# A change to a kernel

A Trainium2 kernel in Tile for eight cores. Each change is traced through the code before it is run; then its result is given, and at the end why.

## The inputs

From the reference program:

~~~python
kernel_name = 'mk_macaron_d2_jaxref_r8_4c7148'
~~~

The reference program's inputs, by name, type and shape, before any split over the cores:

~~~text
L0_attn_x_bld: bfloat16 [8, 512, 128]
L0_attn_Wq: bfloat16 [128, 16, 64]
L0_attn_Wkv_down: bfloat16 [128, 32]
L0_attn_Wk_up: bfloat16 [32, 16, 64]
L0_attn_Wv_up: bfloat16 [32, 16, 64]
L0_attn_Wout: bfloat16 [16, 64, 128]
L0_ffn_W1: bfloat16 [128, 512]
L0_ffn_b1: bfloat16 [512]
L0_ffn_W2: bfloat16 [512, 128]
L0_ffn_b2: bfloat16 [128]
L1_attn_W_attn: bfloat16 [128, 384]
L1_attn_W_proj: bfloat16 [128, 128]
L1_ffn_w_gate: bfloat16 [352, 128]
L1_ffn_w_up: bfloat16 [352, 128]
L1_ffn_w_down: bfloat16 [128, 352]
~~~

## The kernel

This version passes the check below.

~~~python
import numpy as np
import concourse.bass as bass
from concourse import mybir
F32 = mybir.dt.float32
F32R = mybir.dt.float32r
BF = mybir.dt.bfloat16
F16 = mybir.dt.float16
I32 = mybir.dt.int32
ACT = mybir.ActivationFunctionType
ALU = mybir.AluOpType
X = mybir.AxisListType.X
def input_shard_spec():
    return {"L0_attn_x_bld": (("core_a", "core_b", "hbm"), None, None)}
def decay_blocks():
    dl = 241
    nums = np.linspace(0.0, 1.0, dl).astype(np.float32)
    dec = (1.0 - np.power(nums, np.float32(1.0 / np.e))).astype(np.float32)
    vals = np.concatenate([np.ones(15, np.float32), dec])
    k = np.arange(128)[:, None]
    q = np.arange(128)[None, :]
    out = np.zeros((128, 3, 128), np.float32)
    for d in range(3):
        dist = q - k + 128 * d
        out[:, d, :] = np.where(dist >= 0, vals[np.clip(dist, 0, 255)], 0.0)
    return out
THR = (72.0 / 128.0) ** 8
def run_streams(streams, cur, have, start, slots=2):
    n = len(streams)
    clock = list(start)
    need = [None] * n
    want = [False] * n
    held = [None] * n
    free = [(0.0, i) for i in range(slots)]
    alive = set(range(n))
    while alive:
        cand = [j for j in sorted(alive) if (need[j] is None or need[j] in have) and not (want[j] and not free)]
        j = min(cand, key=lambda i: (max(clock[i], min(free)[0]) if want[i] else clock[i], i))
        need[j] = None
        cur[0] = j
        val = None
        if want[j]:
            want[j] = False
            f = min(free)
            free.remove(f)
            held[j] = f[1]
            val = f[1]
            clock[j] = max(clock[j], f[0])
        try:
            r = streams[j].send(val)
        except StopIteration:
            alive.remove(j)
            continue
        if r == "lock":
            want[j] = True
        elif r == "unlock":
            free.append((clock[j], held[j]))
        elif isinstance(r, tuple):
            need[j] = r[1]
        else:
            clock[j] += r
def kernel(tc, ins, outs):
    nc = tc.nc
    out = outs[0]
    from contextlib import ExitStack
    with ExitStack() as es:
        cst = es.enter_context(tc.sbuf_pool(name="cst", bufs=1))
        wk = es.enter_context(tc.sbuf_pool(name="wk", bufs=1))
        wprep = es.enter_context(tc.sbuf_pool(name="wprep", bufs=1))
        big = es.enter_context(tc.sbuf_pool(name="big", bufs=2))
        big4 = es.enter_context(tc.sbuf_pool(name="big4", bufs=4))
        psS = es.enter_context(tc.psum_pool(name="psS", bufs=3))
        psA = es.enter_context(tc.psum_pool(name="psA", bufs=1))
        psM = es.enter_context(tc.psum_pool(name="psM", bufs=3))
        def mm(o, l, r, start, stop, skip=False):
            nc.tensor.matmul(o, lhsT=l, rhs=r, start=start, stop=stop, skip_group_check=skip)
        def mps(shape, dt=F32):
            return psM.tile(shape, dt, name="mps", tag="mps")
        def pps(shape, dt=F32):
            return psS.tile(shape, dt, name="S", tag="S")
        xin = cst.tile([128, 4, 128], BF, name="xin")
        nc.sync.dma_start(out=xin[:], in_=ins["L0_attn_x_bld"][0].rearrange("(j p) d -> p j d", p=128))
        wq = cst.tile([128, 1024], BF, name="wq")
        nc.scalar.dma_start(out=wq[:], in_=ins["L0_attn_Wq"].rearrange("d h k -> d (h k)"))
        wkv = cst.tile([32, 2, 1024], BF, name="wkv")
        nc.sync.dma_start(out=wkv[:, 0, :], in_=ins["L0_attn_Wk_up"].rearrange("c h k -> c (h k)"))
        wat = cst.tile([128, 384], BF, name="wat")
        nc.scalar.dma_start(out=wat[:], in_=ins["L1_attn_W_attn"][:, :])
        wd = cst.tile([128, 32], BF, name="wd")
        nc.sync.dma_start(out=wd[:], in_=ins["L0_attn_Wkv_down"][:, :])
        w1 = cst.tile([128, 512], BF, name="w1")
        nc.scalar.dma_start(out=w1[:], in_=ins["L0_ffn_W1"][:, :])
        b1 = cst.tile([1, 512], BF, name="b1")
        nc.sync.dma_start(out=b1[:], in_=ins["L0_ffn_b1"][None, :])
        b2 = cst.tile([1, 128], BF, name="b2")
        nc.sync.dma_start(out=b2[:], in_=ins["L0_ffn_b2"][None, :])
        w2 = cst.tile([128, 4, 128], BF, name="w2")
        nc.scalar.dma_start(out=w2[:], in_=ins["L0_ffn_W2"].rearrange("(t p) o -> p t o", p=128))
        nc.sync.dma_start(out=wkv[:, 1, :], in_=ins["L0_attn_Wv_up"].rearrange("c h k -> c (h k)"))
        wout = cst.tile([128, 8, 128], BF, name="wout")
        nc.scalar.dma_start(out=wout[:], in_=ins["L0_attn_Wout"].rearrange("(t h) k o -> (h k) t o", h=2))
        wgu = cst.tile([88, 8, 128], BF, name="wgu")
        nc.sync.dma_start(out=wgu[:, 0:4, :], in_=ins["L1_ffn_w_gate"].rearrange("(a p) d -> p a d", p=88))
        nc.sync.dma_start(out=wgu[:, 4:8, :], in_=ins["L1_ffn_w_up"].rearrange("(a p) d -> p a d", p=88))
        wdn = cst.tile([128, 352], BF, name="wdn")
        nc.sync.dma_start(out=wdn[:], in_=ins["L1_ffn_w_down"][:, :])
        wpj = cst.tile([128, 128], BF, name="wpj")
        nc.sync.dma_start(out=wpj[:], in_=ins["L1_attn_W_proj"][:, :])
        dcon = nc.inline_tensor(decay_blocks().astype(mybir.dt.np(BF)) if hasattr(mybir.dt, "np") else decay_blocks().astype(__import__("ml_dtypes").bfloat16), name="decay_tbl")
        dt_sb = cst.tile([128, 3, 128], BF, name="dt_sb")
        nc.scalar.dma_start(out=dt_sb[:], in_=dcon[:, :, :])
        idf = cst.tile([128, 128], F32, name="idf")
        nc.vector.memset(idf[:], 1.0)
        nc.gpsimd.affine_select(out=idf[:], in_=idf[:], pattern=[[1, 128]], compare_op=ALU.is_equal, fill=0.0, base=0, channel_multiplier=-1)
        idb = cst.tile([128, 128], BF, name="idb")
        nc.vector.memset(idb[:], 1.0)
        nc.gpsimd.affine_select(out=idb[:], in_=idb[:], pattern=[[1, 128]], compare_op=ALU.is_equal, fill=0.0, base=0, channel_multiplier=-1)
        onesr = cst.tile([1, 128], BF, name="onesr")
        nc.vector.memset(onesr[:], 1.0)
        onesb = cst.tile([128, 128], BF, name="onesb")
        nc.vector.memset(onesb[:], 1.0)
        negm = cst.tile([128, 128], BF, name="negm")
        nc.gpsimd.memset(negm[:], 0.0)
        nc.gpsimd.affine_select(out=negm[:], in_=negm[:], pattern=[[-1, 128]], compare_op=ALU.is_ge, fill=-1e30, base=0, channel_multiplier=1)
        negt = cst.tile([128, 128], BF, name="negt")
        nc.gpsimd.memset(negt[:], 0.0)
        nc.gpsimd.affine_select(out=negt[:], in_=negt[:], pattern=[[1, 128]], compare_op=ALU.is_ge, fill=-1e30, base=0, channel_multiplier=-1)
        neg4 = negt[:].unsqueeze(1).broadcast_to([128, 4, 128])
        bmask = cst.tile([128, 4, 32], F32, name="bmask")
        nc.vector.memset(bmask[:], 0.0)
        for i in range(4):
            nc.vector.memset(bmask[32 * i : 32 * i + 32, i, :], 1.0)
        mhalf = cst.tile([128, 1], F32, name="mhalf")
        nc.vector.memset(mhalf[:], -0.5)
        xs = [cst.tile([128, 128], F32, name=f"x{j}") for j in range(4)]
        for j in range(4):
            nc.vector.tensor_copy(xs[j][:], xin[:, j, :])
        wdrep = cst.tile([128, 4, 32], BF, name="wdrep")
        for j in range(4):
            nc.gpsimd.tensor_copy(wdrep[:, j, :], wd[:])
        cur = [0]
        def quant(src, P, F, name, floor=1e-12, pool=None, out_bf=False):
            B = F // 16
            def T(dt, n, shape=None):
                nm = f"{name}_{n}" + ("" if pool else str(cur[0]))
                return (pool or wk).tile(shape or [P, F], dt, name=nm, tag=nm)
            def blk(a):
                return a.rearrange("p (b i) -> p b i", i=16)
            am = T(F32, "am", [P, B])
            nc.vector.tensor_reduce(am[:], blk(src), X, ALU.max, apply_absolute_value=True)
            s = T(F32, "s", [P, B])
            nc.vector.tensor_scalar(s[:], am[:], (1.0 + 2.0**-21) / 6.0, floor, ALU.mult, ALU.max)
            inv = T(F32, "inv", [P, B])
            nc.vector.reciprocal(inv[:], s[:])
            y = T(F32, "y")
            nc.vector.tensor_tensor(blk(y[:]), blk(src), inv[:].unsqueeze(2).broadcast_to([P, B, 16]), ALU.mult)
            e = T(F32, "e")
            nc.vector.tensor_scalar(e[:].bitcast(I32), y[:].bitcast(I32), 0x7F800000, 0x00400000, ALU.bitwise_and, ALU.bitwise_or)
            c = e
            nc.vector.tensor_scalar(c[:], e[:], 4194304.0, 6291456.0, ALU.mult, ALU.max)
            t = y
            nc.vector.tensor_tensor(t[:], c[:], y[:], ALU.add)
            u = T(BF, "u")
            nc.vector.tensor_tensor(u[:], t[:], c[:], ALU.subtract)
            if out_bf:
                q = T(BF, "qb")
            else:
                q = e
            (nc.vector if pool else nc.gpsimd).tensor_tensor(blk(q[:]), blk(u[:]), s[:].unsqueeze(2).broadcast_to([P, B, 16]), ALU.mult)
            return q
        Mh = cst.tile([128, 512], BF, name="Mh")
        Ml = cst.tile([128, 512], BF, name="Ml")
        Nh = cst.tile([128, 4, 128], BF, name="Nh")
        Nl = cst.tile([128, 4, 128], BF, name="Nl")
        wqp = cst.tile([128, 2, 16, 32], BF, name="wqp")
        flag = cst.tile([1, 1], I32, name="flag")
        wTh = [cst.tile([128, 352], BF, name=f"wTh{i}") for i in range(2)]
        wTl = [cst.tile([128, 352], BF, name=f"wTl{i}") for i in range(2)]
        dTh = cst.tile([128, 3, 128], BF, name="dTh")
        dTl = cst.tile([128, 3, 128], BF, name="dTl")
        KT = [128, 128, 96]
        bds = []
        def make_bd(i, ps):
            bd = cst.tile([128, 8, 64], BF, name=f"bd{i}")
            nc.gpsimd.memset(bd[:], 0.0)
            pw = ps([128, 8, 32], BF)
            for t in range(8):
                nc.tensor.transpose(pw[:, t, :], wkv[:, i, 128 * t : 128 * t + 128], idb[0:32, 0:32])
            nc.scalar.copy(bd[0:64, :, 0:32], pw[0:64, :, :])
            nc.scalar.copy(bd[64:128, :, 32:64], pw[64:128, :, :])
            bds.append(bd)
        def prep0():
            nc.gpsimd.memset(wqp[:], 0.0)
            for i in range(2):
                nc.gpsimd.tensor_copy(wqp[:, i, :, 0:8], wat[:, 128 * i : 128 * i + 128].rearrange("p (h r) -> p h r", r=8))
            wqT = cst.tile([128, 8, 128], BF, name="wqT")
            pw = pps([128, 8, 128], BF)
            for t in range(8):
                nc.tensor.transpose(pw[:, t, :], wq[:, 128 * t : 128 * t + 128], idb[:])
            nc.scalar.copy(wqT[:], pw[:])
            yield 1.0
            make_bd(0, pps)
            yield 1.0
            fro = cst.tile([128, 8], F32, name="fro")
            bm2 = bmask[:].rearrange("p a c -> p (a c)")
            def bd_evac(ps, name):
                t = wprep.tile([128, 4, 128], BF, name=name, tag=name)
                nc.vector.tensor_tensor(t[:], ps[:], bm2.unsqueeze(1).broadcast_to([128, 4, 128]), ALU.mult)
                return t
            def plain_evac(ps, name):
                t = wprep.tile([128, 4, 128], BF, name=name, tag=name)
                nc.scalar.copy(t[:], ps[:])
                return t
            def mm4(l, r):
                ps = pps([128, 4, 128])
                for g in range(4):
                    mm(ps[:, g, :], l(g), r(g), True, True)
                return ps
            wq4 = wqp[:].rearrange("p i h r -> p i (h r)")
            sides = (
                (lambda g: Mh[:, 128 * g : 128 * g + 128], lambda g: wdrep[:].rearrange("p j c -> p (j c)")),
                (lambda g: wq4[:, 0, 128 * g : 128 * g + 128], lambda g: wq4[:, 1, 128 * g : 128 * g + 128]),
            )
            def gk(L, side):
                f = sides[L][side]
                t = bd_evac(mm4(f, f), f"b{L}{side}")
                return t
            K0 = gk(0, 1)
            G1 = gk(1, 0)
            yield 0.8
            K1 = gk(1, 1)
            pM = pps([128, 512])
            for t in range(8):
                mm(pM[:, 64 * t : 64 * t + 64], wqT[:, t, :], bds[0][:, t, :], True, True)
            nc.scalar.activation(Mh[:], pM[:], ACT.Copy, scale=0.125)
            nc.vector.scalar_tensor_tensor(Ml[:], pM[:], 0.125, Mh[:], ALU.mult, ALU.subtract)
            yield 0.8
            G0 = gk(0, 0)
            Gs, Ks, Ys, Us = (G0, G1), (K0, K1), [None, None], [None, None]
            for L in (1, 0):
                Ys[L] = plain_evac(mm4(lambda g: Gs[L][:, g, :], lambda g: Ks[L][:, g, :]), f"bY{L}")
            yield 0.8
            for L in (1, 0):
                Us[L] = plain_evac(mm4(lambda g: Ks[L][:, g, :], lambda g: Ys[L][:, g, :]), f"bU{L}")
            yield 0.8
            for L in (1, 0):
                Z = mm4(lambda g: Gs[L][:, g, :], lambda g: Us[L][:, g, :])
                sq = wprep.tile([128, 4, 128], F32, name=f"bsq{L}", tag=f"bsq{L}")
                nc.scalar.activation(sq[:], Z[:], ACT.Square, scale=1.0 if L == 0 else 1.0 / 64)
                nc.vector.tensor_reduce(fro[:, 4 * L : 4 * L + 4], sq[:], X, ALU.add)
            yield 0.8
            pf = pps([128, 8])
            mm(pf[:], bm2, fro[:], True, True)
            fmx = cst.tile([128, 1], F32, name="fmx")
            nc.vector.tensor_reduce(fmx[:], pf[:], X, ALU.max)
            yield 1.2
            pf = pps([1, 128])
            nc.tensor.transpose(pf[:], fmx[:], idf[:])
            fm1 = cst.tile([1, 1], F32, name="fm1")
            nc.vector.tensor_reduce(fm1[:], pf[:], X, ALU.max)
            nc.vector.tensor_scalar(flag[:], fm1[:], THR, None, ALU.is_le)
        def prep1():
            del bds[1:]
            make_bd(1, mps)
            yield 1.5
            pN = mps([128, 4, 128])
            for t in range(8):
                p0 = 64 * (t % 2)
                mm(pN[p0 : p0 + 64, t // 2, :], bds[1][:, t, :], wout[:, t, :], True, True)
            nc.scalar.copy(Nh[:], pN[:])
            nc.vector.tensor_tensor(Nl[:], pN[:], Nh[:], ALU.subtract)
            have.add("N")
            yield 3.0
            for i in range(2):
                qgu = quant(wgu[:, 4 * i : 4 * i + 4, :].rearrange("p a d -> p (a d)"), 88, 512, "qw", pool=wprep)
                yield 4.0
                p = mps([128, 352])
                for a in range(4):
                    nc.tensor.transpose(p[:, 88 * a : 88 * a + 88], qgu[:, a * 128 : a * 128 + 128], idf[0:88, 0:88])
                nc.scalar.copy(wTh[i][:], p[:])
                nc.vector.tensor_tensor(wTl[i][:], p[:], wTh[i][:], ALU.subtract)
            yield 1.0
            qdn = quant(wdn[:], 128, 352, "qw", pool=wprep)
            yield 4.0
            p = mps([128, 3, 128])
            for t in range(3):
                nc.tensor.transpose(p[0 : KT[t], t, :], qdn[:, 128 * t : 128 * t + KT[t]], idf[:])
            for sl in ((slice(0, 128), slice(0, 2)), (slice(0, 96), slice(2, 3))):
                nc.scalar.copy(dTh[sl[0], sl[1], :], p[sl[0], sl[1], :])
                nc.vector.tensor_tensor(dTl[sl[0], sl[1], :], p[sl[0], sl[1], :], dTh[sl[0], sl[1], :], ALU.subtract)
            have.add("wq")
            yield 1.0
        def W(shape, dt, name):
            return wk.tile(shape, dt, name=f"{name}_{cur[0]}", tag=f"{name}_{cur[0]}")
        have = set()
        def layernorm(j):
            st = W([128, 6], F32, name="ln_st")
            mv = W([128, 2], F32, name="ln_mv")
            nc.vector.bn_stats(st[:], xs[j][:])
            nc.vector.bn_aggr(mv[:], st[:])
            ve = W([128, 1], F32, name="ln_ve")
            nc.gpsimd.tensor_scalar(ve[:], mv[:, 1:2], 1e-5, None, ALU.add)
            rs = W([128, 1], F32, name="ln_rs")
            nc.gpsimd.tensor_tensor(rs[:], ve[:], mhalf[:], ALU.pow)
            xh = W([128, 128], F32, name="ln_xh")
            nc.vector.tensor_scalar(xh[:], xs[j][:], mv[:, 0:1], rs[:], ALU.subtract, ALU.mult)
            yield 2.0
            return xh
        def transpose_hl(src, name):
            p = mps([128, 128])
            nc.tensor.transpose(p[:], src, idf[:])
            h = W([128, 128], BF, name=name + "h")
            l = W([128, 128], BF, name=name + "l")
            nc.scalar.copy(h[:], p[:])
            nc.vector.tensor_tensor(l[:], p[:], h[:], ALU.subtract)
            yield 1.2
            return h, l
        def ffn0(j):
            xh = yield from layernorm(j)
            th, tl = yield from transpose_hl(xh[:], "xT")
            p = mps([128, 512])
            for t in range(4):
                sl = slice(128 * t, 128 * t + 128)
                mm(p[:, sl], b1[:, sl], onesr[:], True, False)
                mm(p[:, sl], w1[:, sl], th[:], False, False)
                mm(p[:, sl], w1[:, sl], tl[:], False, True)
            hh = W([128, 512], BF, name="hh")
            hl = W([128, 512], BF, name="hl")
            nc.scalar.activation(hh[:], p[:], ACT.Relu)
            nc.vector.scalar_tensor_tensor(hl[:], p[:], 0.0, hh[:], ALU.max, ALU.subtract)
            yield 2.4
            o = mps([128, 128])
            mm(o[:], onesr[:], b2[:], True, False)
            for t in range(4):
                sl = slice(128 * t, 128 * t + 128)
                mm(o[:], hh[:, sl], w2[:, t, :], False, False)
                mm(o[:], hl[:, sl], w2[:, t, :], False, t == 3)
            nc.vector.scalar_tensor_tensor(xs[j][:], o[:], 0.5, xs[j][:], ALU.mult, ALU.add)
            yield 1.5
        latTh = [cst.tile([128, 128], BF, name=f"latTh{j}") for j in range(4)]
        latTl = [cst.tile([128, 128], BF, name=f"latTl{j}") for j in range(4)]
        latv = [cst.tile([128, 65], BF, name=f"latv{j}") for j in range(4)]
        for j in range(4):
            nc.gpsimd.memset(latv[j][:, 32:33], 1.0)
        a0q = {}
        def row_max(j, terms, tag):
            mx = wk.tile([128, 16], F32, name="mx", tag="mx")
            n = 128 * (j + 1)
            for g in range(4):
                for jj in range(4):
                    S = pps([128, 512])
                    for kb in range(j + 1):
                        o = S[:, 128 * kb : 128 * kb + 128]
                        tt = terms(kb, slice(32 * jj, 32 * jj + 32), g)
                        for x, (l, r) in enumerate(tt):
                            mm(o, l, r, x == 0, kb < j and x == len(tt) - 1)
                        if kb == j:
                            mm(o, idb[:], negm[:], False, True)
                    c = 4 * jj + g
                    nc.vector.tensor_reduce(mx[:, c : c + 1], S[:, 0:n], X, ALU.max)
            nm = wk.tile([128, 16], BF, name="nm", tag="nm")
            nc.vector.tensor_scalar(nm[:], mx[:], -1.0, None, ALU.mult)
            D = big4.tile([128, 16, 128], BF, name="D" + tag, tag=tag)
            nc.vector.tensor_tensor(D[:], idb[:].unsqueeze(1).broadcast_to([128, 16, 128]), nm[:].unsqueeze(2).broadcast_to([128, 16, 128]), ALU.mult)
            yield 20.0
            return D
        def attn0_pre(j):
            xh = yield from layernorm(j)
            th, tl = yield from transpose_hl(xh[:], "xT")
            p = mps([128, 128])
            wdr = wdrep[:].rearrange("p j c -> p (j c)")
            mm(p[:], wdr, th[:], True, False)
            mm(p[:], wdr, tl[:], False, True)
            nc.scalar.copy(latTh[j][:], p[:])
            nc.vector.tensor_tensor(latTl[j][:], p[:], latTh[j][:], ALU.subtract)
            p = mps([128, 32])
            mm(p[:], th[:], wd[:], True, False)
            mm(p[:], tl[:], wd[:], False, True)
            nc.scalar.copy(latv[j][:, 0:32], p[:])
            nc.vector.tensor_tensor(latv[j][:, 33:65], p[:], latv[j][:, 0:32], ALU.subtract)
            have.add(("a0", j))
            yield 1.5
            p = mps([128, 512])
            for g in range(4):
                sl = slice(128 * g, 128 * g + 128)
                mm(p[:, sl], Mh[:, sl], th[:], True, False)
                mm(p[:, sl], Mh[:, sl], tl[:], False, False)
                mm(p[:, sl], Ml[:, sl], th[:], False, True)
            qh = W([128, 512], BF, name="a0qh")
            ql = W([128, 512], BF, name="a0ql")
            nc.scalar.copy(qh[:], p[:])
            nc.vector.tensor_tensor(ql[:], p[:], qh[:], ALU.subtract)
            a0q[j] = (qh, ql)
            yield 2.5
        def pv0(num, j, kb, Ph, Pl):
            for i in range(2):
                for g in range(4):
                    c, x = 4 * i + g, 2 * g + i
                    first, last = kb == 0 and c == 0, kb == j and c == 7
                    mm(num[:, x, :], Ph[:, c, :], latv[kb][:, 0:33], first, False, True)
                    mm(num[:, x, 0:32], Ph[:, c, :], latv[kb][:, 33:65], False, False, True)
                    mm(num[:, x, :], Pl[:, c, :], latv[kb][:, 0:33], False, last, True)
        def attn0(j, slow):
            qh, ql = a0q[j]
            for kb in range(j):
                yield ("need", ("a0", kb))
            if slow:
                slot = yield "lock"
                D = yield from row_max(j, lambda kb, r, g: [(qh[r, 128 * g : 128 * g + 128], latTh[kb][r, :]), (ql[r, 128 * g : 128 * g + 128], latTh[kb][r, :]), (qh[r, 128 * g : 128 * g + 128], latTl[kb][r, :])], "a1P")
            rd = W([128, 2, 8], F32, name="rd")
            y = W([128, 4, 4, 32], F32, name="a0y")
            for half in range(2):
                if not slow:
                    slot = yield "lock"
                num = psA.tile([128, 8, 33], F32, name=f"num{slot}", tag=f"num{slot}")
                for kb in range(j + 1):
                    P = big4.tile([128, 8, 128], F32, name="a0P", tag="a0P")
                    Ph = P[:].rearrange("p h q -> p (h q)").bitcast(BF).rearrange("p (h q two) -> p h q two", h=8, two=2)[:, :, :, 1]
                    Pl = big4.tile([128, 8, 128], BF, name="a0Pl", tag="a0Pl")
                    Ss = [pps([128, 512]) for i in range(2)]
                    for i in range(2):
                        if slow:
                            mm(Ss[i][:], onesb[:], D[:, 4 * (2 * half + i) : 4 * (2 * half + i) + 4, :], True, False)
                        if kb == j:
                            mm(Ss[i][:], idb[:], neg4, not slow, False)
                    for x, (a, b) in enumerate(((latTh[kb], qh), (latTh[kb], ql), (latTl[kb], qh))):
                        for i in range(2):
                            r = slice(32 * (2 * half + i), 32 * (2 * half + i) + 32)
                            mm(Ss[i][:], a[r, :], b[r, :], x == 0 and not slow and kb != j, x == 2)
                    for i in range(2):
                        hs = slice(4 * i, 4 * i + 4)
                        nc.scalar.activation(P[:, hs, :].rearrange("p g q -> p (g q)"), Ss[i][:], ACT.Exp)
                        eng = nc.gpsimd if i == 0 else nc.vector
                        eng.tensor_tensor(Pl[:, hs, :], P[:, hs, :], Ph[:, hs, :], ALU.subtract)
                    yield 1.0
                    if kb > 0:
                        pv0(num, j, kb - 1, *prev)
                    prev = (Ph, Pl)
                    if kb == j:
                        yield 2.5
                        pv0(num, j, kb, *prev)
                        yield 0.8
                nc.vector.reciprocal(rd[:, half, :], num[:, :, 32])
                nc.vector.tensor_tensor(y[:, :, 2 * half : 2 * half + 2, :], num[:, :, 0:32].rearrange("p (g i) c -> p g i c", i=2), rd[:, half, :].rearrange("p (g i) -> p g i", i=2).unsqueeze(3).broadcast_to([128, 4, 2, 32]), ALU.mult)
                if not slow:
                    yield 0.8
                    yield "unlock"
            if slow:
                yield "unlock"
            yf = y[:].rearrange("p g i c -> p (g i c)")
            p = mps([128, 512])
            for g in range(4):
                nc.tensor.transpose(p[:, 128 * g : 128 * g + 128], yf[:, 128 * g : 128 * g + 128], idf[:])
            yh = W([128, 512], BF, name="a0yh")
            yl = W([128, 512], BF, name="a0yl")
            nc.scalar.copy(yh[:], p[:])
            nc.vector.tensor_tensor(yl[:], p[:], yh[:], ALU.subtract)
            yield 2.0
            yield ("need", "N")
            o = mps([128, 128])
            for g in range(4):
                sl = slice(128 * g, 128 * g + 128)
                mm(o[:], yh[:, sl], Nh[:, g, :], g == 0, False)
                mm(o[:], yl[:, sl], Nh[:, g, :], False, False)
                mm(o[:], yh[:, sl], Nl[:, g, :], False, g == 3)
            nc.vector.tensor_tensor(xs[j][:], o[:], xs[j][:], ALU.add)
            yield 1.5
        def ffn1(j, last):
            xh = yield from layernorm(j)
            q = quant(xh[:], 128, 128, "qx")
            yield ("need", "wq")
            yield 2.6
            th, tl = yield from transpose_hl(q[:], "xT")
            ps = []
            for i in range(2):
                p = mps([128, 352])
                mm(p[:], th[:], wTh[i][:], True, False)
                mm(p[:], tl[:], wTh[i][:], False, False)
                mm(p[:], th[:], wTl[i][:], False, True)
                ps.append(p)
            g, u = ps
            ta = W([128, 352], F32, name="ta")
            nc.scalar.activation(ta[:], g[:], ACT.Tanh, scale=0.5)
            a1 = W([128, 352], F32, name="a1")
            nc.vector.scalar_tensor_tensor(a1[:], ta[:], 1.0, g[:], ALU.add, ALU.mult)
            h = a1
            nc.vector.tensor_tensor(h[:], a1[:], u[:], ALU.mult)
            yield 3.0
            if last and j == 3:
                have.add("late")
            q = quant(h[:], 128, 352, "qh", 2e-12, out_bf=last)
            yield 4.5
            p = mps([128, 3, 128], BF if last else F32)
            for t in range(3):
                nc.tensor.transpose(p[0 : KT[t], t, :], q[:, 128 * t : 128 * t + KT[t]], idb[:] if last else idf[:])
            hh = W([128, 3, 128], BF, name="hqh")
            hl = W([128, 3, 128], BF, name="hql")
            for sl in ((slice(0, 128), slice(0, 2)), (slice(0, 96), slice(2, 3))):
                nc.scalar.copy(hh[sl[0], sl[1], :], p[sl[0], sl[1], :])
                if not last:
                    nc.vector.tensor_tensor(hl[sl[0], sl[1], :], p[sl[0], sl[1], :], hh[sl[0], sl[1], :], ALU.subtract)
            yield 1.5
            o = mps([128, 128])
            for t in range(3):
                k = KT[t]
                mm(o[:], hh[0:k, t, :], dTh[0:k, t, :], t == 0, last and t == 2)
                if last:
                    continue
                mm(o[:], hl[0:k, t, :], dTh[0:k, t, :], False, False)
                mm(o[:], hh[0:k, t, :], dTl[0:k, t, :], False, t == 2)
            nc.vector.scalar_tensor_tensor(xs[j][:], o[:], 0.25, xs[j][:], ALU.mult, ALU.add)
            yield 1.5
        kT = [cst.tile([128, 4, 128], F32R, name=f"kT{j}") for j in range(4)]
        va = [cst.tile([128, 2, 16, 8], BF, name=f"va{j}") for j in range(4)]
        def pv1(num, nv, j, kb, P, PD):
            for h in range(16):
                c = 4 * (h % 4) + h // 4
                mm(num[:, 128 + h : 129 + h], P[:, c, :], onesb[:, 0:1], kb == 0 and h == 0, False, True)
            if PD is not None:
                for h in range(16):
                    c = 4 * (h % 4) + h // 4
                    mm(nv[:, h, :], PD[:, c, :], va[kb][:, 0, h, :], False, False, True)
                    mm(nv[:, h, :], PD[:, c, :], va[kb][:, 1, h, :], False, kb == j and h == 15, True)
        def attn1(j, slow):
            xh = yield from layernorm(j)
            th, tl = yield from transpose_hl(xh[:], "xT")
            wq_ = wqp[:].rearrange("p i h r -> p i (h r)")
            qT = W([128, 4, 128], F32R, name="a1q")
            for i, dst in ((1, kT[j]), (0, qT)):
                p = mps([128, 4, 128])
                for g in range(4):
                    mm(p[:, g, :], wq_[:, i, 128 * g : 128 * g + 128], th[:], True, False)
                    mm(p[:, g, :], wq_[:, i, 128 * g : 128 * g + 128], tl[:], False, True)
                nc.scalar.copy(dst[:], p[:])
                yield 1.2
            p = mps([128, 128])
            mm(p[:], th[:], wat[:, 256:384], True, False)
            mm(p[:], tl[:], wat[:, 256:384], False, True)
            pv = p[:].rearrange("p (h r) -> p h r", r=8)
            nc.scalar.copy(va[j][:, 0], pv)
            nc.vector.tensor_tensor(va[j][:, 1], pv, va[j][:, 0], ALU.subtract)
            have.add(("a1", j))
            yield 1.0
            if slow:
                for kb in range(j):
                    yield ("need", ("a1", kb))
            slot = yield "lock"
            if slow:
                D = yield from row_max(j, lambda kb, r, g: [(qT[r, g, :], kT[kb][r, g, :])], "a0P")
            num = psA.tile([128, 144], F32, name=f"num{slot}", tag=f"num{slot}")
            nv = num[:, 0:128].rearrange("p (h r) -> p h r", r=8)
            kb0 = max(0, j - 2)
            for kb in range(j + 1):
                yield ("need", ("a1", kb))
                P = big4.tile([128, 16, 128], BF, name="a1P", tag="a1P")
                for pr in range(2):
                    Ss = [psS.tile([128, 4, 128], F32, name="S", tag="S") for i in range(2)]
                    for i in range(2):
                        if slow:
                            mm(Ss[i][:], onesb[:], D[:, 4 * (2 * pr + i) : 4 * (2 * pr + i) + 4, :], True, False)
                        if kb == j:
                            mm(Ss[i][:], idb[:], neg4, not slow, False, True)
                    for g in range(4):
                        for i in range(2):
                            r = slice(32 * (2 * pr + i), 32 * (2 * pr + i) + 32)
                            mm(Ss[i][:, g, :], kT[kb][r, g, :], qT[r, g, :], not slow and kb != j, True, True)
                    for i in range(2):
                        c = 8 * pr + 4 * i
                        nc.scalar.activation(P[:, c : c + 4, :], Ss[i][:], ACT.Exp, scale=float(1.0 / np.sqrt(8.0)))
                    if pr == 0:
                        yield 1.0
                PD = None
                if kb >= kb0:
                    PD = big4.tile([128, 16, 128], BF, name="a1PD", tag="a0P")
                    nc.vector.tensor_tensor(PD[:], P[:], dt_sb[:, j - kb, :].unsqueeze(1).broadcast_to([128, 16, 128]), ALU.mult)
                yield 1.0
                if kb > 0:
                    pv1(num, nv, j, kb - 1, *prev)
                prev = (P, PD)
                if kb == j:
                    yield 2.5
                    pv1(num, nv, j, kb, *prev)
                    yield 0.8
            rd = W([128, 16], F32, name="rd")
            nc.vector.reciprocal(rd[:], num[:, 128:144])
            y = W([128, 16, 8], F32, name="a1y")
            nc.vector.tensor_tensor(y[:], nv, rd[:].unsqueeze(2).broadcast_to([128, 16, 8]), ALU.mult)
            yield 0.7
            yield "unlock"
            p = mps([128, 128])
            nc.tensor.transpose(p[:], y[:].rearrange("p h r -> p (h r)"), idf[:])
            yT = W([128, 128], F16, name="a1yT")
            nc.scalar.copy(yT[:], p[:])
            o = mps([128, 128])
            mm(o[:], yT[:], wpj[:], True, True)
            yield 1.5
            nc.vector.tensor_tensor(xs[j][:], o[:], xs[j][:], ALU.add)
            yield 1.5
        mine = cst.tile([128, 4, 128], BF, name="mine")
        def fresh():
            have.clear()
            return have
        def stream_pre(j):
            yield from ffn0(j)
        def stream(j, slow):
            yield from attn0_pre(j)
            yield from attn0(j, slow)
            yield from ffn0(j)
            yield from ffn1(j, False)
            yield from attn1(j, slow)
            yield from ffn1(j, True)
            nc.gpsimd.tensor_copy(mine[:, j, :], xs[j][:])
            have.add(f"t{j}")
        ev = [cst.tile([128, 8, n * 128], BF, name=f"every{n}") for n in (3, 1)]
        def gather(cc):
            yield ("need", "t0")
            yield ("need", "t1")
            yield ("need", "t2")
            cc.remote_dma_broadcast_einops(ev[0][:], mine[:, 0:3, :].rearrange("p j d -> p (j d)"), remote_sem=cc.sems[0], repeat="R p f -> S p R f")
            yield 6.0
            yield ("need", "late")
            cc.wait_inc(cc.sems[0], 16, acquire=[ev[0][:]])
            for r in range(8):
                eng = nc.sync if r % 2 == 0 else nc.scalar
                eng.dma_start(out=out[r, 0:384, :].rearrange("(j p) d -> p j d", p=128), in_=ev[0][:, r, :].rearrange("p (j d) -> p j d", j=3))
        def arm(slow):
            with tc.collective(replica_groups=[list(range(8))], shared_outs=[ev[0][:], ev[1][:]], sems=2) as cc:
                run_streams([stream(j, slow) for j in range(4)] + [prep1(), gather(cc)], cur, fresh(), [0.0, 0.5, 1.0, 1.5, 12.0, 0.0], 1 if slow else 2)
                cc.remote_dma_broadcast_einops(ev[1][:], mine[:, 3, :], remote_sem=cc.sems[1], repeat="R p f -> S p R f")
                cc.wait_inc(cc.sems[1], 16, acquire=[ev[1][:]])
            for r in range(2):
                eng = nc.sync if r % 2 == 0 else nc.scalar
                eng.dma_start(out=out[4 * r : 4 * r + 4, 384:512, :].rearrange("r p d -> p r d"), in_=ev[1][:, 4 * r : 4 * r + 4, :])
        run_streams([stream_pre(j) for j in range(4)] + [prep0()], cur, have, [0.0, 0.7, 1.4, 2.1, -12.0])
        fv = nc.values_load(flag[0:1, 0:1], min_val=0, max_val=1)
        with tc.If(fv == 1) as cmp, tc.manual_schedule(engines={mybir.EngineType.PE}):
            arm(False)
        with cmp.Else():
            arm(True)
~~~

## The check

Each version is built for the chip and then run in the instruction-level simulator with its race detector on. The run must end, and the outputs must be finite and agree with the reference within bounds. A version can fail by a data race, a semaphore race, a deadlock, NaN or inf, wrong values, a read of memory that it has not written, or a refusal by the build. The simulator fills memory that was never written with NaN and refuses most reads of bytes that still belong to an earlier tile. Tile gives a tile its slot at its first write; tiles of one tag take their slots in the order in which the code first writes them, while other ready work may be reordered; a deadlock over slots is found when the kernel is built.

## Change 1, to the kernel above

~~~diff
--- before.py
+++ after.py
@@ -297,10 +297,8 @@
             mv = W([128, 2], F32, name="ln_mv")
             nc.vector.bn_stats(st[:], xs[j][:])
             nc.vector.bn_aggr(mv[:], st[:])
-            ve = W([128, 1], F32, name="ln_ve")
-            nc.gpsimd.tensor_scalar(ve[:], mv[:, 1:2], 1e-5, None, ALU.add)
             rs = W([128, 1], F32, name="ln_rs")
-            nc.gpsimd.tensor_tensor(rs[:], ve[:], mhalf[:], ALU.pow)
+            nc.gpsimd.tensor_scalar(rs[:], mv[:, 1:2], 1e-5, -0.5, ALU.add, ALU.pow)
             xh = W([128, 128], F32, name="ln_xh")
             nc.vector.tensor_scalar(xh[:], xs[j][:], mv[:, 0:1], rs[:], ALU.subtract, ALU.mult)
             yield 2.0
~~~

### Trace

1. The diff has one hunk, in `layernorm(j)`.
   - Removed: the tile `ve` (`W([128, 1], F32, name="ln_ve")`, tag `ln_ve_{cur}`, pool `wk`), its writer `nc.gpsimd.tensor_scalar(ve[:], mv[:, 1:2], 1e-5, None, ALU.add)`, and `nc.gpsimd.tensor_tensor(rs[:], ve[:], mhalf[:], ALU.pow)`.
   - Added: `nc.gpsimd.tensor_scalar(rs[:], mv[:, 1:2], 1e-5, -0.5, ALU.add, ALU.pow)`.
   - Untouched: `st`, `mv`, `rs`, `xh`, every PSUM tag, every explicit semaphore. `mhalf` keeps its memset and loses its only reader.

2. Argument order of the new call. `quant` writes `nc.vector.tensor_scalar(s[:], am[:], (1.0 + 2.0**-21) / 6.0, floor, ALU.mult, ALU.max)`, so the positions are out, in, scalar1, scalar2, op0, op1. The new call therefore forms `(mv[:,1] + 1e-5)` and raises it to -0.5. With a variance of 1.0 the old pair gave 1.00001 ** -0.5, and the new line gives the same expression. `pow` is not commutative: could the operands be swapped? The old `tensor_tensor(rs, ve, mhalf, ALU.pow)` has the base first. In `tensor_scalar` the stream is the left operand, as `ALU.subtract` in `xh = (xs - mean) * rs` shows: `tensor_scalar(xh[:], xs[j][:], mv[:, 0:1], rs[:], ALU.subtract, ALU.mult)`. For op1 the running value is likewise on the left if the chain is uniform; the printed op1 uses are `mult`, `max` and `bitwise_or`, all commutative, so they do not settle it. A reversed op1 would need its own flag, and none is passed. The swapped form would be (-0.5) ** 1.00001, which is NaN; nothing printed selects that.

3. Legality on the engine. Is `pow` allowed on GpSimd as op1 with an immediate? The previous code already ran `ALU.pow` on `nc.gpsimd` as a tensor operation, and `nc.gpsimd.tensor_scalar` with an immediate `ALU.add` on the same `[128, 1]` F32 shape. Two immediates with two ops are used on VectorE in `quant`. The Trainium skill does not say whether GpSimd refuses `pow` in the scalar form. Both ops are arithmetic, so no bitwise and arithmetic mix arises, unlike a case where the stream mode would have to change. Operands: `mv[:, 1:2]` is F32 SBUF, `rs` is F32 SBUF; no PSUM operand is given to GpSimd, which the Trainium skill's page "PSUM — Partial Sum Buffer" forbids.

4. Dependencies. `mv` is written by `nc.vector.bn_aggr(mv[:], st[:])` and read by GpSimd; `rs` is written by GpSimd and read by VectorE in `xh`. Both are tile accesses that Tile tracks, so a wait is emitted for each crossing. The previous GpSimd to GpSimd edge through `ve` is gone, and with it its wait. Does anything else rely on that edge? `ve` had only one reader, and no other line names `ln_ve`. On slot reuse, `mv` (bufs=1) is overwritten by the next layernorm of the same stream only after `xh` and the new GpSimd line have read it, both being recorded accessors. This closes.

5. First, middle and last trips. For `cur[0] = 0`, `stream_pre(0)` calls `ffn0`, then `layernorm(0)`: tags `ln_st_0`, `ln_mv_0`, `ln_rs_0`, `ln_xh_0`, written in code order. A middle trip, `attn1(2, ...)`, uses `_2` tags the same way. The last, `ffn1(3, True)`, writes `rs` before `xh` reads it. No tag is dropped in one place and read in another. `yield 2.0` is unchanged, so the stream order that `run_streams` chooses at trace time is identical, and PE's manual order in `arm(False)` is the same. The PSUM slot order is therefore unchanged, and no new slot cycle can form.

6. Space and unused tile. The `ve` tags vanish, so SBUF use shrinks. `mhalf` is written and never read. Would an unread tile be refused? Nothing in the printed code or check lists a written but unread tile as a failure; the memset still gives it its slot and its release depends on that memset alone. This closes on the listed failures.

7. Numerics. The intermediate sum was stored as F32 in `ve`; now it stays inside the instruction. On the Trainium skill's GPSIMD page the ordinary elementwise path computes in fp32, so the sum is rounded to the same width. A difference of one ulp in `rs` would be about 1e-7 relative. The FP4-style rounding in `quant` could flip on ties, but such flips would be rare, and the same kind of noise already exists through the hi/lo splits. The base is variance + 1e-5 > 0, so `pow` stays finite.

8. Weighing. No race, deadlock or space fault follows from the lines. The riskiest access is the fused `tensor_scalar` with `ALU.pow` as op1 on GpSimd, whose value order follows the left-operand convention seen in `xh`, and whose result Tile orders before `xh`. The remaining doubt is a refusal of that op form. The forecast is a pass.

Verdict before the run: it passes the check (chance of passing: 90 in 100).

### Result

The version was refused by the build.

~~~text
AssertionError: tensor_scalar on nc.gpsimd: op0=add and op1=pow must each be one of bypass, add, subtract, mult, max, min, is_equal, is_gt, is_ge, is_le, is_lt, the Pool engine's TENSOR_SCALAR op set (neuron-cc: NCC_IXCG966 "Instruction engine check failed (Pool)"; a bit-vector op pair is a Vector-engine-only form there, NCC_IBIR766). not_equal and the bit-vector ops run on nc.vector.tensor_scalar; divide, pow, mod and abs_max on neither engine's tensor_scalar
~~~

## Why change 1 failed

Another version passed the same check. Against the failing version:

~~~diff
--- before.py
+++ after.py
@@ -297,8 +297,10 @@
             mv = W([128, 2], F32, name="ln_mv")
             nc.vector.bn_stats(st[:], xs[j][:])
             nc.vector.bn_aggr(mv[:], st[:])
+            ve = W([128, 1], F32, name="ln_ve")
+            nc.vector.tensor_scalar(ve[:], mv[:, 1:2], 1e-5, None, ALU.add)
             rs = W([128, 1], F32, name="ln_rs")
-            nc.gpsimd.tensor_scalar(rs[:], mv[:, 1:2], 1e-5, -0.5, ALU.add, ALU.pow)
+            nc.gpsimd.tensor_tensor(rs[:], ve[:], mhalf[:], ALU.pow)
             xh = W([128, 128], F32, name="ln_xh")
             nc.vector.tensor_scalar(xh[:], xs[j][:], mv[:, 0:1], rs[:], ALU.subtract, ALU.mult)
             yield 2.0
~~~

The fused line `nc.gpsimd.tensor_scalar(rs[:], mv[:, 1:2], 1e-5, -0.5, ALU.add, ALU.pow)` puts `ALU.pow` in the op1 place of a `tensor_scalar` on `nc.gpsimd`. The message states the rule: on that engine op0 and op1 must each be one of bypass, add, subtract, mult, max, min, is_equal, is_gt, is_ge, is_le, is_lt. `add` is in the list and `pow` is not, so the builder's assertion stops at this instruction, before any slot, wait or value is at issue. The rule comes from the message.

The passing kernel also computes `pow` on `nc.gpsimd`, but as `nc.gpsimd.tensor_tensor(rs[:], ve[:], mhalf[:], ALU.pow)`, with the exponent in a tile. Its scalar instruction there uses only `ALU.add`. The list names `tensor_scalar`, and the `tensor_tensor` form builds and passes.

The single hunk of the repair restores `ve` and the `tensor_tensor` line, which removes the refused form: a cure, not a silenced check. It also puts the add on `nc.vector`. The message does not require that move, since `add` is in the Pool list and the original kernel passed with the add on `nc.gpsimd`. Moving the whole fused form to `nc.vector` would not help, because the message bars `pow` on either engine's `tensor_scalar`.

On a chip. The build refuses this version, so no program exists and nothing reaches a chip.

The trace in hindsight. Step 3 went wrong. It asked whether `pow` is allowed "on GpSimd as op1 with an immediate" and drew its support from `ALU.pow` in a `tensor_tensor` and `ALU.add` in a `tensor_scalar`, as if two legal forms made their combination legal. It left that question open, yet step 8 turned it into a pass at 90.

The printed code gave a warning: the passing kernel keeps a whole tile, `mhalf`, memset to -0.5, only to feed `pow` through `tensor_tensor`, and no `tensor_scalar` in that kernel uses `pow` on any engine. That hints at the limit without proving it; the exact op list is in the message.

Step 2's list of printed op1 uses, `mult`, `max` and `bitwise_or`, is right for `tensor_scalar`, and it says itself that they do not settle the operand order; the build stopped before that order mattered. Step 6's remark on the unread `mhalf` was not reached.

To carry over. When a change fuses two instructions, check each ALU op against the set allowed for that instruction form on that engine: `pow` accepted in `tensor_tensor` on `nc.gpsimd` does not make it legal in `tensor_scalar`. A constant tile kept only to feed such an op is a reason to doubt the scalar form.
